# A change to a kernel

A Trainium2 kernel in Tile for eight cores. Each change is traced through the code before it is run; then its result is given, and at the end why.

## The inputs

From the reference program:

~~~python
kernel_name = 'mk_xattn_ffn_d1_seqx_r8_8928dd'
~~~

The reference program's inputs, by name, type and shape, before any split over the cores:

~~~text
x: bfloat16 [32, 128, 128]
ctx_2048: bfloat16 [32, 128, 256]
mask_BxS2_fk1: bfloat16 [32, 128]
L0_xattn_W_src: bfloat16 [256, 256]
L0_xattn_b_src: bfloat16 [256]
L0_xattn_W_tgt: bfloat16 [128, 128]
L0_xattn_b_tgt: bfloat16 [128]
L0_xattn_W_out: bfloat16 [128, 256]
L0_xattn_b_out: bfloat16 [128]
L0_ffn_gate_w: bfloat16 [8, 128]
L0_ffn_gate_b: bfloat16 [8]
L0_ffn_w0: bfloat16 [8, 256, 128]
L0_ffn_b0: bfloat16 [8, 256]
L0_ffn_w1: bfloat16 [8, 256, 128]
L0_ffn_b1: bfloat16 [8, 256]
L0_ffn_w2: bfloat16 [8, 128, 256]
L0_ffn_b2: bfloat16 [8, 128]
~~~

## The kernel

This version passes the check below.

~~~python
import contextlib
import concourse.bass as bass
import concourse.tile as tile
from concourse import mybir
from concourse.libnrt import (
    PhysicalAddress,
    get_dma_mask_from_physical,
    logical_to_physical_core_id,
)
from concourse.masks import make_identity
BF16 = mybir.dt.bfloat16
F16 = mybir.dt.float16
F32 = mybir.dt.float32
ACT = mybir.ActivationFunctionType
ALU = mybir.AluOpType
AX = mybir.AxisListType
CORES = ("core_a", "core_b", "hbm")
SHIFT = 3.5
LO, HI = 0.03125, 32768.0
NE = 8
WARM = 5
def input_shard_spec():
    return {
        "x": (CORES, None, None),
        "ctx_2048": (CORES, None, None),
        "mask_BxS2_fk1": (CORES, None),
        "L0_ffn_w0": (CORES, None, None),
        "L0_ffn_w1": (CORES, None, None),
        "L0_ffn_w2": (CORES, None, None),
        "L0_ffn_b0": (CORES, None),
        "L0_ffn_b1": (CORES, None),
    }
def kernel(tc, ins, outs):
    nc = tc.nc
    pe, dve, act, pool, sp = nc.tensor, nc.vector, nc.scalar, nc.gpsimd, nc.sync
    out = outs[0]
    x, ctxd, mask = ins["x"], ins["ctx_2048"], ins["mask_BxS2_fk1"]
    st = contextlib.ExitStack()
    with st:
        cst = st.enter_context(tc.sbuf_pool(name="cst", bufs=1))
        sb = st.enter_context(tc.sbuf_pool(name="sb", bufs=1))
        ps = st.enter_context(tc.psum_pool(name="ps", bufs=3))
        pss = st.enter_context(tc.psum_pool(name="pss", bufs=1))
        def psum(shape, dt=F32, name="pt"):
            return ps.tile(shape, dt, name=name, tag="pt")
        def bank(tag, shape, dt=F32):
            return pss.tile(shape, dt, name=tag, tag=tag)
        misc = bank("misc", [128, 512])
        wall = sb.tile([128, 8, 6, 128], F16, name="wall")
        bads = sb.tile([128, 8, 1], F32, name="bads")
        again = sb.tile([128, 8, 2, 256], BF16, name="again")
        every = sb.tile([128, 8, 2, 256], BF16, name="every")
        cc = st.enter_context(tc.collective(replica_groups=[list(range(8))], shared_outs=[wall[:], every[:], bads[:], again[:]], sems=6))
        blk = contextlib.ExitStack()
        blk.enter_context(tc.block(schedule_with_timeline_sim=True))
        marks = {}
        def mark(name, inst):
            marks[name] = inst
        def in_order(*names):
            for first, then in zip(names, names[1:]):
                tc.add_manual_dep(marks[then].ins, marks[first].ins.name, mybir.DependencyInfo(mybir.DependencyClass.NoSync, mybir.DependencyReason.DATA), reason="order")
        def stoke(n, tag, after):
            for _ in range(n):
                f = bank(tag, [128, 512])
                mm = pe.matmul(f[:], lhsT=ones2[:, 0:128], rhs=ones2[:], start=True, stop=True)
                tc.add_manual_dep(mm.ins, after.ins.name, mybir.DependencyInfo(mybir.DependencyClass.Sync, mybir.DependencyReason.DATA), reason="warm")
        xs = sb.tile([128, 2, 2, 128], BF16, name="xs")
        ctx = sb.tile([128, 4, 256], BF16, name="ctx")
        wtgt = sb.tile([128, 128], BF16, name="wtgt")
        wsrc = sb.tile([128, 2, 256], BF16, name="wsrc")
        mskr = sb.tile([128, 512], BF16, name="mskr")
        mskb = mskr[:].rearrange("c (a o p j) -> c a o j p", a=2, o=1, j=2)
        bqp = sb.tile([128, 8, 32], BF16, name="bqp")
        w1n = sb.tile([128, 2, 128], BF16, name="w1n")
        w0n = sb.tile([128, 2, 128], BF16, name="w0n")
        w2n = sb.tile([128, 256], BF16, name="w2n")
        b1c = sb.tile([128, 2], BF16, name="b1c")
        b0c = sb.tile([128, 2], BF16, name="b0c")
        wout = sb.tile([128, 256], BF16, name="wout")
        bvc = sb.tile([128, 1], BF16, name="bvc")
        boutr = sb.tile([128, 128], BF16, name="boutr")
        gbb = sb.tile([128, 8], BF16, name="gbb")
        gws = sb.tile([8, 128], BF16, name="gws")
        b2s = sb.tile([8, 128], BF16, name="b2s")
        idf = cst.tile([128, 128], F32, name="idf")
        ones = cst.tile([128, 128], BF16, name="ones")
        ones2 = cst.tile([128, 512], BF16, name="ones2")
        shf = cst.tile([128, 1], F32, name="shf")
        eps = cst.tile([128, 1], F32, name="eps")
        mhalf = cst.tile([128, 4], F32, name="mhalf")
        sel = cst.tile([128, 2, 4, 32], BF16, name="sel")
        x2f = sb.tile([128, 2, 256], F16, name="x2f")
        scr = sb.tile([128, 2], F32, name="scr")
        sp.dma_start(out=xs[:].rearrange("p a j d -> p a (j d)"),
                     in_=x[:, :, :].rearrange("b t d -> (b t) d").rearrange("(a p j) d -> p a (j d)", a=2, j=2))
        sp.dma_start(out=wsrc[:], in_=ins["L0_xattn_W_src"][:, :].rearrange("(c o) i -> o c i", c=2))
        sp.dma_start(out=ctx[:], in_=ctxd[:, :, :].rearrange("b s i -> s b i"))
        make_identity(nc, idf[:])
        dve.memset(ones2[:], 1.0)
        dve.memset(ones[:], 1.0)
        dve.memset(shf[:], -SHIFT)
        dve.memset(eps[:], 1e-5)
        dve.memset(mhalf[:], -0.5)
        dve.memset(sel[:], 0.0)
        dve.memset(bqp[:], 0.0)
        dve.memset(boutr[:], 0.0)
        gwc = sb.tile([128, 128], F32, name="gwc")
        pool.memset(gwc[:], 0.0)
        for i in range(WARM):
            pe.matmul(misc[:], lhsT=ones2[:, 0:128], rhs=ones2[:], start=True, stop=True)
        sp.dma_start(out=wtgt[:], in_=ins["L0_xattn_W_tgt"][:, :])
        mflat = mask[:, :].rearrange("b t -> (b t)")
        sp.dma_start(out=mskr[:], in_=mflat.rearrange("(o n) -> o n", o=1).to_broadcast([128, 512]))
        with nc.allow_non_contiguous_dma(reason="small vectors"):
            sp.dma_start(out=bqp[0:1, :, 0:16], in_=ins["L0_xattn_b_tgt"][:].rearrange("(o h i) -> o h i", o=1, h=8))
            sp.dma_start(out=w1n[:], in_=ins["L0_ffn_w1"][0, :, :].rearrange("(p c) d -> p c d", c=2))
            sp.dma_start(out=w0n[:], in_=ins["L0_ffn_w0"][0, :, :].rearrange("(p c) d -> p c d", c=2))
            sp.dma_start(out=w2n[:], in_=ins["L0_ffn_w2"][0, :, :])
            pool.dma_start(out=b1c[:], in_=ins["L0_ffn_b1"][0, :].rearrange("(p c) -> p c", c=2))
            pool.dma_start(out=b0c[:], in_=ins["L0_ffn_b0"][0, :].rearrange("(p c) -> p c", c=2))
            sp.dma_start(out=wout[:], in_=ins["L0_xattn_W_out"][:, :])
            pool.dma_start(out=bvc[:], in_=ins["L0_xattn_b_src"][128:256].rearrange("(o c) -> o c", c=1))
            sp.dma_start(out=boutr[0:1, :], in_=ins["L0_xattn_b_out"][:].rearrange("(o c) -> o c", o=1))
            sp.dma_start(out=gws[:], in_=ins["L0_ffn_gate_w"][:, :])
            sp.dma_start(out=gbb[:], in_=ins["L0_ffn_gate_b"][:].rearrange("(o c) -> o c", o=1).to_broadcast([128, 8]))
            sp.dma_start(out=b2s[:], in_=ins["L0_ffn_b2"][:, :])
        act.activation(scr[:, 0:1], shf[:], ACT.Exp)
        dve.tensor_copy(sel[:, :, :, 0:16], idf[:].rearrange("p (g h i) -> p g h i", g=2, h=4))
        idb = cst.tile([128, 128], BF16, name="idb")
        dve.tensor_copy(idb[:], idf[:])
        idh = cst.tile([128, 128], F16, name="idh")
        dve.tensor_copy(idh[:], idf[:])
        idh2 = cst.tile([128, 128], F16, name="idh2")
        dve.tensor_scalar(out=idh2[:], in0=idf[:], scalar1=0.5, scalar2=None, op0=ALU.mult)
        def selw(g):
            return sel[:, g].rearrange("p h i -> p (h i)")
        mvs, rs = {}, {}
        def stats1(src, pref, j):
            if j == 0:
                mvs[pref] = sb.tile([128, 2, 2], F32, name=pref + "mv")
                rs[pref] = sb.tile([128, 2, 6], F32, name=pref + "bs")
            bn = dve.bn_stats(rs[pref][:, j, :], src[:, j, :])
            mark(f"{pref}bs{j}", bn)
        def stats2(pref, root=False):
            bs, mv = rs[pref], mvs[pref]
            for j in range(2):
                dve.bn_aggr(mv[:, j, :], bs[:, j, :])
            ve = sb.tile([128, 2], F32, name=pref + "ve")
            if root:
                act.activation(ve[:], mv[:, :, 1], ACT.Sqrt, bias=eps[:, 0:1])
                r = rs[pref] = sb.tile([128, 2], F32, name=pref + "r")
                dve.reciprocal(r[:], ve[:])
                return
            mark(pref + "ve", dve.tensor_scalar(out=ve[:], in0=mv[:, :, 1], scalar1=1e-5, scalar2=None, op0=ALU.add))
            r = rs[pref] = sb.tile([128, 2], F32, name=pref + "r")
            pool.tensor_tensor(out=r[:], in0=ve[:], in1=mhalf[:, 0:2], op=ALU.pow)
        def stats(src, pref, root=False):
            for j in range(2):
                stats1(src, pref, j)
            stats2(pref, root)
        def normalize(eng, src, dst, pref):
            for j in range(2):
                nm = eng.tensor_scalar(out=dst[:, j, :], in0=src[:, j, :], scalar1=mvs[pref][:, j, 0:1], scalar2=rs[pref][:, j:j + 1], op0=ALU.subtract, op1=ALU.mult)
            if pref == "l20":
                mark("n20", nm)
        xn = sb.tile([128, 2, 2, 128], F32, name="xn")
        xh = sb.tile([128, 2, 2, 128], F16, name="xh")
        xl = sb.tile([128, 2, 2, 128], F16, name="xl")
        qT = sb.tile([128, 2, 2, 2, 128], F16, name="qT")
        kT = sb.tile([128, 2, 2, 2, 128], F16, name="kT")
        ctxT = sb.tile([128, 2, 2, 256], BF16, name="ctxT")
        wqT = sb.tile([128, 2, 128], BF16, name="wqT")
        wkT = sb.tile([128, 2, 2, 128], BF16, name="wkT")
        et = sb.tile([128, 2, 4, 2, 2, 128], F16, name="et")
        pxts, pscs = {}, {}
        def ctx_half(a, eng):
            pct = psum([128, 2, 2, 128], BF16) if a else bank("psc1", [128, 2, 2, 128], BF16)
            for ic in range(2):
                for b in range(2):
                    mm = pe.transpose(pct[:, ic, b, :], ctx[:, 2 * a + b, ic * 128:(ic + 1) * 128], idb[:])
            mark(f"ct{a}", mm)
            mark(f"ctx{a}", eng(ctxT[:, a], pct[:].rearrange("p c b s -> p c (b s)")))
        def xt_half(a, eng):
            pxt = pxts[a] = (psum([128, 256])[:] if a else misc[:, 0:256]).rearrange("p (j n) -> p j n", j=2)
            for j in range(2):
                mark(f"xt{a}", pe.transpose(pxt[:, j, :], xn[:, a, j, :], idf[:]))
            eng(xh[:, a], pxt)
        def xl_half(a):
            mark(f"xl{a}", dve.tensor_tensor(out=xl[:, a], in0=pxts[a], in1=xh[:, a], op=ALU.subtract))
        def q_half(a):
            pq = bank("psc0", [128, 2, 2, 128])
            for g in range(2):
                pe.matmul(pq[:, g], lhsT=wqT[:, g, :], rhs=xh[:, a], start=True, stop=False)
                pe.matmul(pq[:, g], lhsT=bqp[:, 4 * g:4 * g + 4, :].rearrange("o h i -> o (h i)"), rhs=ones2[:, 0:256], start=False, stop=True)
            mark(f"q{a}", dve.tensor_tensor(out=qT[:, a], in0=pq[:], in1=mskb[:, a].to_broadcast([128, 2, 2, 128]), op=ALU.mult))
        def k_half(a, eng):
            pk = psum([128, 2, 256]) if a else bank("psc3", [128, 2, 256])
            for g in range(2):
                for ic in range(2):
                    pe.matmul(pk[:, g, :], lhsT=wkT[:, ic, g, :], rhs=ctxT[:, a, ic, :], start=ic == 0, stop=ic == 1)
            mark(f"k{a}", eng(kT[:, a].rearrange("p g b s -> p g (b s)"), pk[:]))
        def score_half(a):
            psc = pscs[a] = [bank(f"psc{h}", [128, 2, 2, 128]) for h in range(4)]
            for b in range(2):
                for g in range(2):
                    for h in range(4):
                        mark(f"s{a}", pe.matmul(psc[h][:, b, g, :].rearrange("p (j t) -> p j t", j=2),
                                                lhsT=kT[32 * h:32 * h + 32, a, g, b, :],
                                                rhs=qT[32 * h:32 * h + 32, a, g, :, 64 * b:64 * b + 64],
                                                start=True, stop=True, skip_group_check=True))
        def exp_half(a):
            for h in range(4):
                act.activation(et[:, a, h].rearrange("p b g t -> p (b g t)"), pscs[a][h][:].rearrange("p b g t -> p (b g t)"), ACT.Exp, bias=shf[:, 0:1], scale=0.25)
        w1p = sb.tile([128, 2, 128], F16, name="w1p")
        w0p = sb.tile([128, 2, 128], F16, name="w0p")
        mine = sb.tile([128, 6, 128], F16, name="mine")
        def expert_fold(wp, wn, bc):
            for c in range(2):
                pool.tensor_tensor(out=wp[:, c, :], in0=wn[:, c, :], in1=wn[:, c, 127:128].to_broadcast([128, 128]), op=ALU.subtract)
            pool.tensor_copy(wp[:, :, 127], bc[:])
        def turn_w2():
            pw2 = psum([128, 2, 128], BF16)
            for c in range(2):
                pe.transpose(pw2[:, c, :], w2n[:].rearrange("p (h c) -> p c h", c=2)[:, c, :], idb[:])
            act.copy(mine[:, 4:6], pw2[:])
        def turn_w01():
            pw = psum([128, 4, 128], F16)
            for c in range(2):
                pe.transpose(pw[:, c, :], w1p[:, c, :], idh[:])
            for c in range(2):
                pe.transpose(pw[:, 2 + c, :], w0p[:, c, :], idh[:])
            dve.tensor_copy(mine[:, 0:4], pw[:])
        wvT = sb.tile([128, 2, 128], BF16, name="wvT")
        ind = sb.tile([128, 4], F32, name="ind")
        va = sb.tile([128, 4, 8, 17], F16, name="va")
        bvb = sb.tile([128, 128], BF16, name="bvb")
        woT = sb.tile([128, 2, 128], BF16, name="woT")
        gwT = sb.tile([128, 8], F32, name="gwT")
        woF = sb.tile([128, 128], F32, name="woF")
        pind = misc[:, 256:260]
        def keep_mask():
            for b in range(4):
                pe.matmul(pind[:, b:b + 1], lhsT=mskr[:, b * 128:(b + 1) * 128], rhs=idb[:, 0:1], start=True, stop=True, skip_group_check=True)
            dve.tensor_scalar(out=ind[:], in0=pind, scalar1=0.0, scalar2=None, op0=ALU.not_equal)
            pool.tensor_copy(va[:, :, :, 16], ind[:].rearrange("p (b h) -> p b h", h=1).to_broadcast([128, 4, 8]))
        def value_weights():
            pwt = psum([128, 2, 128], BF16)
            for ic in range(2):
                mm = pe.transpose(pwt[:, ic, :], wsrc[:, 1, ic * 128:(ic + 1) * 128], idb[:])
                if ic == 0:
                    mark("vw", mm)
            act.copy(wvT[:], pwt[:])
        def values():
            pv = psum([128, 4, 128])
            for b in range(4):
                for ic in range(2):
                    pe.matmul(pv[:, b, :], lhsT=ctxT[:, b // 2, ic, 128 * (b % 2):128 * (b % 2) + 128], rhs=wvT[:, ic, :], start=ic == 0, stop=ic == 1)
            mark("va", dve.tensor_tensor(out=va[:, :, :, 0:16], in0=pv[:].rearrange("p b (h i) -> p b h i", h=8),
                              in1=ind[:].rearrange("p (b h i) -> p b h i", h=1, i=1).to_broadcast([128, 4, 8, 16]), op=ALU.mult))
        def out_weights():
            pwt2 = psum([128, 2, 128], BF16)
            for ic in range(2):
                pe.transpose(pwt2[:, ic, :], wout[:, ic * 128:(ic + 1) * 128], idb[:])
            act.copy(woT[:], pwt2[:])
            pool.tensor_copy(woF[:], woT[:, 1, :])
        gsum = sb.tile([8, 1], F32, name="gsum")
        def gate_weights():
            mark("gsum", dve.reduce_sum(gsum[:], gws[:], axis=AX.X))
            dve.tensor_scalar(out=gsum[:], in0=gsum[:], scalar1=1.0 / 128, scalar2=None, op0=ALU.mult)
            dve.tensor_scalar(out=gwc[0:8, :], in0=gws[:], scalar1=gsum[:, 0:1], scalar2=None, op0=ALU.subtract)
            pgw = psum([128, 128])
            pe.transpose(pgw[:], gwc[:], idf[:])
            dve.tensor_copy(gwT[:], pgw[:, 0:8])
        rd = sb.tile([128, 2, 2, 8], F32, name="rd")
        u = sb.tile([128, 2, 2, 128], F32, name="u")
        uT = sb.tile([128, 2, 2, 128], F32, name="uT")
        x1 = sb.tile([128, 2, 2, 128], F32, name="x1")
        n2 = sb.tile([128, 2, 2, 128], F16, name="n2")
        x2T = sb.tile([128, 2, 2, 128], F32, name="x2T")
        gT = sb.tile([8, 2, 2, 128], F16, name="gT")
        gb = sb.tile([128, 2, 8, 256], F16, name="gb")
        xg = sb.tile([128, 2, 8, 256], F16, name="xg")
        lgs, tops, s12s, ges, ths, ggs = {}, {}, {}, {}, {}, {}
        dm = sb.tile([128, 2, 2, 8], F32, name="dm")
        okc = sb.tile([128, 32], BF16, name="okc")
        cnt = sb.tile([128, 1], F32, name="cnt")
        bad = sb.tile([128, 1], F32, name="bad")
        anybad = sb.tile([128, 1], mybir.dt.int32, name="anybad")
        def safe_check():
            dve.tensor_scalar(out=okc[:], in0=dm[:].rearrange("p a b h -> p (a b h)"), scalar1=HI, scalar2=None, op0=ALU.is_le)
            pf = psum([128, 32])
            pe.matmul(pf[:], lhsT=ones[:], rhs=okc[:], start=True, stop=True)
            dve.reduce_sum(cnt[:], pf[:], axis=AX.X)
            dve.tensor_scalar(out=bad[:], in0=cnt[:], scalar1=4096.0, scalar2=None, op0=ALU.not_equal)
        neg = sb.tile([128, 512], F32, name="neg")
        sm = sb.tile([128, 4, 128], F32, name="sm")
        qs = sb.tile([128, 128], F16, name="qs")
        rmx = sb.tile([128, 4], F32, name="rmx")
        ets = sb.tile([128, 4, 128], F16, name="ets")
        def true_max_half(a):
            for b in range(2):
                for g in range(2):
                    ngb = neg[:, 128 * (2 * a + b):128 * (2 * a + b) + 128].rearrange("p (h s) -> p h s", h=1)
                    dve.tensor_copy(qs[:].rearrange("c (j t) -> c j t", j=2), qT[:, a, g, :, 64 * b:64 * b + 64])
                    for h in range(4):
                        pr = bank(f"psc{h}", [128, 128])
                        pe.matmul(pr[:].rearrange("p (h s) -> p h s", h=1), lhsT=qs[32 * h:32 * h + 32, :], rhs=kT[32 * h:32 * h + 32, a, g, b, :], start=True, stop=True)
                        dve.tensor_tensor(out=sm[:, h:h + 1, :], in0=pr[:].rearrange("p (h s) -> p h s", h=1), in1=ngb, op=ALU.add)
                    dve.reduce_max(rmx[:], sm[:], axis=AX.X)
                    dve.tensor_scalar(out=rmx[:], in0=rmx[:], scalar1=-0.25, scalar2=None, op0=ALU.mult)
                    for h in range(4):
                        act.activation(ets[:, h, :], sm[:, h, :], ACT.Exp, bias=rmx[:, h:h + 1], scale=0.25)
                    prt = psum([128, 4, 128], F16)
                    for h in range(4):
                        pe.transpose(prt[:, h, :], ets[:, h, :], idh[:])
                    dve.tensor_copy(et[:, a, :, b, g, :], prt[:])
        def av_half(a, flag=True):
            pu = misc[:, 0:272].rearrange("p (b h i) -> p b h i", b=2, h=8)
            for b in range(2):
                for g in range(2):
                    for h in range(4):
                        pe.matmul(pu[:, b, g * 4 + h, :], lhsT=et[:, a, h, b, g, :], rhs=va[:, 2 * a + b, g * 4 + h, :], start=True, stop=True, skip_group_check=True)
            mark(f"rd{a}", dve.reciprocal(rd[:, a], pu[:, :, :, 16]))
            mark(f"u{a}", dve.tensor_tensor(out=u[:, a].rearrange("p b (h i) -> p (b h) i", h=8),
                              in0=pu[:, :, :, 0:16].rearrange("p b h i -> p (b h) i"),
                              in1=rd[:, a].rearrange("p b (h i) -> p (b h) i", i=1).to_broadcast([128, 16, 16]), op=ALU.mult))
            if flag:
                dve.scalar_tensor_tensor(out=dm[:, a], in0=rd[:, a], scalar=LO * HI, in1=pu[:, :, :, 16], op0=ALU.mult, op1=ALU.max)
        pos = {}
        def proj_half(a, eng):
            po = pos[a] = bank("psc2", [128, 2, 128]) if a else psum([128, 2, 128])
            for j in range(2):
                pe.matmul(po[:, j, :], lhsT=idb[:], rhs=xs[:, a, j, :], start=j == 0, stop=False, skip_group_check=True)
                pe.matmul(po[:, j, :], lhsT=bvb[:], rhs=woT[:, 1, :], start=False, stop=False, skip_group_check=True)
                pe.matmul(po[:, j, :], lhsT=ones[:], rhs=boutr[:], start=False, stop=False, skip_group_check=True)
                mm = pe.matmul(po[:, j, :], lhsT=xh[:, a, j, :], rhs=woT[:, 0, :], start=False, stop=False, skip_group_check=True)
                if j == 0:
                    mark(f"po{a}", mm)
                pe.matmul(po[:, j, :], lhsT=xl[:, a, j, :], rhs=woT[:, 0, :], start=False, stop=False, skip_group_check=True)
            put = bank("psc3", [128, 2, 128]) if a else psum([128, 2, 128])
            for b in range(2):
                pe.transpose(put[:, b, :], u[:, a, b, :], idf[:])
            mark(f"uT{a}", eng(uT[:, a].rearrange("c j (b p) -> c b j p", b=2), put[:].rearrange("c b (j p) -> c b j p", j=2)))
        def proj2_half(a):
            po = pos[a]
            for j in range(2):
                mm = pe.matmul(po[:, j, :], lhsT=uT[:, a, j, :], rhs=woF[:], start=False, stop=True, skip_group_check=True)
                if j == 0:
                    mark(f"pu{a}", mm)
        def raw_half(a, eng):
            pct = psum([128, 2, 128])
            for j in range(2):
                pe.transpose(pct[:, j, :], x1[:, a, j, :], idf[:])
            mark(f"x2T{a}", eng(x2T[:, a], pct[:]))
        def trans_half(a):
            pnt = psum([128, 2, 128], F16)
            for j in range(2):
                mark(f"tr{a}", pe.transpose(pnt[:, j, :], n2[:, a, j, :], idh[:]))
            mark(f"x2f{a}", dve.tensor_copy(x2f[0:127, a].rearrange("c (j p) -> c j p", j=2), pnt[0:127]))
        def gate_logits(a):
            pl = psum([128, 2, 8])
            for j in range(2):
                pe.matmul(pl[:, j, :], lhsT=x2T[:, a, j, :], rhs=gwT[:], start=True, stop=True)
            lg = lgs[a] = sb.tile([128, 2, 8], F32, name=f"lg{a}")
            for j in range(2):
                mark(f"lg{a}", dve.scalar_tensor_tensor(out=lg[:, j, :], in0=pl[:, j, :], scalar=rs[f"l2{a}"][:, j:j + 1], in1=gbb[:], op0=ALU.mult, op1=ALU.add))
        def gate_top(a):
            lg = lgs[a]
            top = tops[a] = sb.tile([128, 2, 8], F32, name=f"top{a}")
            for j in range(2):
                dve.max(top[:, j, :], lg[:, j, :])
        def gate_sum(a):
            lg, top = lgs[a], tops[a]
            s12 = s12s[a] = sb.tile([128, 2, 1], F32, name=f"s12{a}")
            dve.tensor_tensor(out=s12[:], in0=top[:, :, 0:1], in1=top[:, :, 1:2], op=ALU.add)
            ge = ges[a] = sb.tile([128, 2, 8], F32, name=f"ge{a}")
            dve.tensor_tensor(out=ge[:], in0=lg[:], in1=top[:, :, 1:2].to_broadcast([128, 2, 8]), op=ALU.is_ge)
        def gate_tanh(a):
            lg = lgs[a]
            ce = sb.tile([128, 2, 8], F32, name=f"ce{a}")
            mark(f"ce{a}", dve.scalar_tensor_tensor(out=ce[:], in0=s12s[a][:].to_broadcast([128, 2, 8]), scalar=-0.5, in1=lg[:], op0=ALU.mult, op1=ALU.add))
            th = ths[a] = sb.tile([128, 2, 8], F32, name=f"th{a}")
            act.activation(th[:], ce[:], ACT.Tanh)
        def gate2_half(a):
            gg = ggs[a] = sb.tile([128, 2, 8], F16, name=f"gg{a}")
            mark(f"gg{a}", dve.scalar_tensor_tensor(out=gg[:], in0=ths[a][:], scalar=1.0, in1=ges[a][:], op0=ALU.add, op1=ALU.mult))
        def weigh(a, ep, eng):
            mark(f"w{a}{ep}", eng.tensor_tensor(
                out=xg[:, a, 2 * ep:2 * ep + 2], in0=gb[:, a, 2 * ep:2 * ep + 2],
                in1=x2f[:, a].rearrange("c (e n) -> c e n", e=1).to_broadcast([128, 2, 256]), op=ALU.mult))
        def spread(a, ep, eng):
            gg = ggs[a]
            pg = psum([128, 2, 2, 128]) if a or ep > 1 else bank(f"psc{3 - ep}", [128, 2, 2, 128])
            for i in range(2):
                for j in range(2):
                    pe.matmul(pg[:, i, j, :], lhsT=gg[:, j, 2 * ep + i:2 * ep + i + 1].to_broadcast([128, 128]), rhs=idh2[:], start=True, stop=True)
            act.copy(gb[:, a, 2 * ep:2 * ep + 2].rearrange("p e (j n) -> p e j n", j=2), pg[:])
            weigh(a, ep, eng)
        rows = [nc.dram_tensor(f"gate_rows{a}", [8, 256], F16) for a in range(2)]
        def deal(a, e0):
            sp.dma_start(out=rows[a][:, :], in_=gT[:, a].rearrange("e j n -> e (j n)"))
            sp.dma_start(out=gb[:, a, e0:8], in_=rows[a][e0:8, :].rearrange("(o e) n -> o e n", o=1).to_broadcast([128, 8 - e0, 256]))
        def gtrans(a):
            pgt = psum([8, 2, 128], F16)
            for j in range(2):
                pe.transpose(pgt[:, j, :], ggs[a][:, j, :], idh[:])
            mark(f"gT{a}", dve.tensor_scalar(out=gT[:, a], in0=pgt[:], scalar1=0.5, scalar2=None, op0=ALU.mult))
        y = sb.tile([128, 2, 2, 128], BF16, name="y")
        sl = sb.tile([128, 2, 8, 512], F16, name="sl")
        ag = sb.tile([128, 2, 8, 2, 256], F16, name="ag")
        paccs = {}
        def up(a, e):
            p1 = bank(f"psc{e % 2}", [128, 512])
            for c in range(2):
                pe.matmul(p1[:, c * 256:(c + 1) * 256], lhsT=wall[:, e, c, :], rhs=x2f[:, a], start=True, stop=True)
            act.activation(sl[:, a, e, :], p1[:], ACT.Silu)
        p0s = sb.tile([128, 8, 512], F16, name="p0s")
        def gated(a, e, tag=None, split=False):
            p0 = psum([128, 512]) if tag == "pt" else bank(tag or f"psc{2 + e % 2}", [128, 512])
            for c in range(2):
                pe.matmul(p0[:, c * 256:(c + 1) * 256], lhsT=wall[:, e, 2 + c, :], rhs=xg[:, a, e, :], start=True, stop=True)
            if split:
                act.copy(p0s[:, e, :], p0[:])
            mark(f"ag{a}{e}", dve.tensor_tensor(out=ag[:, a, e].rearrange("p c n -> p (c n)"), in0=p0s[:, e, :] if split else p0[:], in1=sl[:, a, e, :], op=ALU.mult))
        def down(a, e):
            if e == 7:
                for j in range(2):
                    pe.matmul(paccs[a][:, j, :], lhsT=gT[:, a, j, :], rhs=b2s[:], start=False, stop=False, skip_group_check=True)
            if e == 0:
                paccs[a] = misc[:, 0:256].rearrange("p (j n) -> p j n", j=2)
            for c in range(2):
                for j in range(2):
                    pe.matmul(paccs[a][:, j, :], lhsT=ag[:, a, e, c, j * 128:(j + 1) * 128], rhs=wall[:, e, 4 + c, :], start=e == 0 and c == 0 and j == 0, stop=e == 7 and c == 1, skip_group_check=True)
        def finish_half(a):
            dve.tensor_tensor(out=y[:, a], in0=paccs[a], in1=x1[:, a], op=ALU.add)
        stats(xs[:, 0], "l10")
        normalize(dve, xs[:, 0], xn[:, 0], "l10")
        pwk = bank("psc0", [128, 2, 2, 128])
        for ic in range(2):
            for g in range(2):
                pe.matmul(pwk[:, ic, g, :], lhsT=wsrc[:, 0, ic * 128:(ic + 1) * 128], rhs=selw(g), start=True, stop=True)
        act.copy(wkT[:], pwk[:])
        ctx_half(0, dve.tensor_copy)
        xt_half(0, act.copy)
        pwq = bank("psc2", [128, 2, 128])
        for g in range(2):
            pe.matmul(pwq[:, g, :], lhsT=wtgt[:], rhs=selw(g), start=True, stop=True)
        act.copy(wqT[:], pwq[:])
        k_half(0, act.copy)
        q_half(0)
        stats(xs[:, 1], "l11")
        expert_fold(w1p, w1n, b1c)
        expert_fold(w0p, w0n, b0c)
        value_weights()
        score_half(0)
        exp_half(0)
        normalize(dve, xs[:, 1], xn[:, 1], "l11")
        ctx_half(1, dve.tensor_copy)
        turn_w2()
        keep_mask()
        out_weights()
        xt_half(1, dve.tensor_copy)
        turn_w01()
        pool.tensor_copy(bvb[:], bvc[:, 0:1].to_broadcast([128, 128]))
        pool.memset(x2f[:], 1.0)
        blk.close()
        inc = cc.remote_dma_broadcast_einops(wall[:].rearrange("p r c d -> p r (c d)"), mine[:].rearrange("p c d -> p (c d)"), remote_sem=cc.sems[0], repeat="R p f -> S p R f")
        cc.wait_inc(cc.sems[0], inc, acquire=[wall[:]])
        blk.enter_context(tc.block(schedule_with_timeline_sim=True))
        values()
        k_half(1, dve.tensor_copy)
        q_half(1)
        score_half(1)
        exp_half(1)
        xl_half(0)
        av_half(0)
        xl_half(1)
        act.activation(scr[:, 1:2], et[:, 1, 3, 1, 1, 127:128], ACT.Silu)
        proj_half(0, dve.tensor_copy)
        proj2_half(0)
        av_half(1)
        proj_half(1, act.copy)
        gate_weights()
        stats(pos[0], "l20")
        mark("x10", dve.tensor_copy(x1[:, 0], pos[0][:]))
        raw_half(0, act.copy)
        stoke(1, "psc0", marks["x10"])
        gate_logits(0)
        normalize(dve, x1[:, 0], n2[:, 0], "l20")
        trans_half(0)
        stoke(2, "psc1", marks["lg0"])
        gate_top(0)
        gate_sum(0)
        gate_tanh(0)
        gate2_half(0)
        proj2_half(1)
        stats(pos[1], "l21")
        act.copy(x1[:, 1], pos[1][:])
        raw_half(1, act.copy)
        normalize(dve, x1[:, 1], n2[:, 1], "l21")
        spread(0, 0, dve)
        up(0, 0)
        spread(0, 1, dve)
        up(0, 1)
        gtrans(0)
        deal(0, 4)
        trans_half(1)
        gate_logits(1)
        gate_top(1)
        gate_sum(1)
        gate_tanh(1)
        gate2_half(1)
        gtrans(1)
        deal(1, 4)
        spread(1, 0, pool)
        spread(1, 1, pool)
        up(0, 2)
        gated(0, 0, "psc3")
        up(0, 3)
        gated(0, 1, "psc2")
        up(0, 4)
        down(0, 0)
        gated(0, 2)
        up(0, 5)
        down(0, 1)
        gated(0, 3)
        up(0, 6)
        down(0, 2)
        weigh(0, 2, dve)
        weigh(0, 3, pool)
        up(0, 7)
        down(0, 3)
        gated(0, 4)
        up(1, 0)
        safe_check()
        for e in range(5, 8):
            gated(0, e)
            up(1, e - 4)
            down(0, e - 1)
        up(1, 4)
        weigh(1, 2, pool)
        weigh(1, 3, pool)
        gated(1, 0)
        down(0, 7)
        up(1, 5)
        gated(1, 1, "psc3", split=True)
        finish_half(0)
        up(1, 6)
        up(1, 7)
        for e in range(2, 8):
            gated(1, e, ("pt", "psc2", "psc3", "psc0", "psc1", "pt")[e - 2], split=e in (3, 5))
            down(1, e - 2)
        down(1, 6)
        down(1, 7)
        finish_half(1)
        in_order("xl0", "va", "k1", "q1", "u0", "xl1")
        in_order("uT0", "gsum")
        in_order("s1", "po0")
        in_order("l20ve", "rd1")
        in_order("l20ve", "x10")
        in_order("l10ve", "l11bs0")
        in_order("l10ve", "l11bs1")
        in_order("x10", "x2f0")
        in_order("n20", "lg0")
        in_order("ctx1", "q0")
        in_order("tr0", "pu1")
        in_order("ag01", "lg1")
        in_order("ce1", "ag02")
        in_order("gg1", "gT1", "ag03")
        in_order(*[f"ag1{e}" for e in range(8)])
        in_order("w02", "ag03")
        blk.close()
        inc = cc.remote_dma_broadcast_einops(bads[:], bad[:], remote_sem=cc.sems[3], repeat="R p f -> S p R f")
        cc.wait_inc(cc.sems[3], inc, acquire=[bads[:]])
        orow = out[:, :, :].rearrange("b t d -> (b t) d").rearrange("(r a p j) d -> p r a (j d)", r=8, a=2, j=2)
        def gather(slot, dst, eng, engines):
            for arm in tc.SwitchCoreId(engines, n=256):
                rank = arm.logical % 8
                p0id = logical_to_physical_core_id(arm.logical - rank, arm.node_id_4, trn_type="TRN2")
                pa = PhysicalAddress.from_phys(p0id, node_id=arm.node_id_4)
                m = get_dma_mask_from_physical(int(arm) % 128, p0id)
                if rank:
                    for a in range(2):
                        cc.remote_dma(dst[:, rank, a, :], y[:, a].rearrange("p j d -> p (j d)"), remote_sem=cc.sems[slot + a], pid=pa.pnc, routing_id=pa.rid, dma_engine_mask=m)
                else:
                    tot = 0
                    for r in range(1, 8):
                        pr = logical_to_physical_core_id(arm.logical + r, arm.node_id_4, trn_type="TRN2")
                        tot += bin(get_dma_mask_from_physical(pr, p0id)).count("1")
                    cc.wait_entry_barrier(synchronizes=[dst[:]])
                    for a in range(2):
                        cc.wait_inc(cc.sems[slot + a], tot, acquire=[dst[:, :, a, :]])
                    for a in range(2):
                        eng.dma_start(out=orow[:, 0, a, :], in_=y[:, a].rearrange("p j d -> p (j d)"))
                        eng.dma_start(out=orow[:, 1:8, a, :], in_=dst[:, 1:8, a, :])
        gather(1, every, sp, [mybir.EngineType.Pool, mybir.EngineType.SP])
        dve.reduce_max(anybad[:], bads[:].rearrange("p r o -> p (r o)"), axis=AX.X)
        flag = nc.values_load(anybad[0:1, 0:1], engines=(mybir.EngineType.Pool, mybir.EngineType.Activation, mybir.EngineType.PE, mybir.EngineType.DVE))
        with tc.If(flag != 0, preferred_fallthrough_block=False):
            dve.tensor_scalar(out=neg[:], in0=mskr[:], scalar1=0.0, scalar2=-1e30, op0=ALU.is_equal, op1=ALU.mult)
            for a in range(2):
                true_max_half(a)
                av_half(a, False)
                proj_half(a, dve.tensor_copy)
                proj2_half(a)
                stats(pos[a], f"l2{a}")
                act.copy(x1[:, a], pos[a][:])
                raw_half(a, act.copy)
                normalize(dve, x1[:, a], n2[:, a], f"l2{a}")
                trans_half(a)
                gate_logits(a)
                gate_top(a)
                gate_sum(a)
                gate_tanh(a)
                gate2_half(a)
                gtrans(a)
                for e in range(8):
                    if e % 2 == 0:
                        spread(a, e // 2, dve)
                    up(a, e)
                    gated(a, e)
                    down(a, e)
                finish_half(a)
            gather(4, again, pool, [mybir.EngineType.Pool])
~~~

## The check

Each version is built for the chip and then run in the instruction-level simulator with its race detector on. The run must end, and the outputs must be finite and agree with the reference within bounds. A version can fail by a data race, a semaphore race, a deadlock, NaN or inf, wrong values, a read of memory that it has not written, or a refusal by the build. The simulator fills memory that was never written with NaN and refuses most reads of bytes that still belong to an earlier tile. Tile gives a tile its slot at its first write; tiles of one tag take their slots in the order in which the code first writes them, while other ready work may be reordered; a deadlock over slots is found when the kernel is built.

## Change 1, to the kernel above

~~~diff
--- before.py
+++ after.py
@@ -558,11 +558,11 @@
         in_order("s1", "po0")
         in_order("l20ve", "rd1")
         in_order("l20ve", "x10")
+        in_order("xt0", "ct1", "vw")
         in_order("l10ve", "l11bs0")
         in_order("l10ve", "l11bs1")
         in_order("x10", "x2f0")
         in_order("n20", "lg0")
-        in_order("ctx1", "q0")
         in_order("tr0", "pu1")
         in_order("ag01", "lg1")
         in_order("ce1", "ag02")
~~~

### Trace

1. The diff has two hunks, both in the ordering calls before the second `blk.close()`.
   - Added: `in_order("xt0", "ct1", "vw")`. This makes two NoSync edges between TensorE transposes. They write `misc` (xt0), the pool tag "pt" tile `pct` of `ctx_half(1)` (ct1) and the "pt" tile `pwt` of `value_weights` (vw).
   - Removed: `in_order("ctx1", "q0")`. This was one NoSync edge between two VectorE instructions, the copy into `ctxT[:, 1]` and the multiply into `qT[:, 0]`.
   No shape, index or semaphore argument changes.

2. Direction of the added edges. `in_order` runs `for first, then in zip(names, names[1:])` and calls `tc.add_manual_dep(marks[then].ins, marks[first].ins.name, ...)`, so `then` comes after `first`. Trip one puts ct1 after xt0. Trip two, the last, puts vw after ct1.

3. Which instructions hold these names?
   - xt0: `mark(f"xt{a}", pe.transpose(pxt[:, j, :], ...))` runs for j=0 and j=1 and the second overwrites the first, so xt0 is the j=1 transpose into `misc[:, 0:256]`.
   - ct1: `mark(f"ct{a}", mm)` stands after the double loop, so it names the fourth transpose of `ctx_half(1)` (ic=1, b=1).
   - vw: `if ic == 0: mark("vw", mm)`, so it names the first of two transposes in `value_weights`, which is also the first write of `pwt`.
   All three names exist before the call, so there is no KeyError.

4. Does xt0 before ct1 close a loop? `xt_half(0)` reads `xn[:, 0]` and `idf` and writes `misc`. Its inputs come from `stats(xs[:, 0], "l10")` and `normalize`, neither of which needs ctx half 1. The code also writes `xt_half(0)` before `ctx_half(1)`. This edge is harmless.

5. Does ct1 before vw close a loop through data? `ctx_half(1)` reads `ctx` and `idb`. `value_weights` reads `wsrc[:, 1]` and `idb`. Neither reads the other's result, so there is no cycle by data alone.

6. Does it close a loop through slots? `psum` gives every tile `tag="pt"` from a pool with `bufs=3`. The "pt" tiles in the code's order for the first block follow.
   - `ctx_half(0)` takes `bank("psc1", ...)`, `xt_half(0)` takes `misc` and `k_half(0)` takes `bank("psc3", ...)`, so none of these is "pt".
   - First "pt" tile: `pwt` of `value_weights()`.
   - `score_half(0)` uses psc0 to psc3.
   - Second: `pct` of `ctx_half(1)`, since `psum(...) if a` is taken at a=1.
   - Third `pw2`, fourth `pwt2`, fifth `pxt` of `xt_half(1)`, sixth `pw`.
   Tile makes tiles of one tag get their first write in the code's order. So vw, the first write of `pwt`, must come before the first write of `pct`, the transpose at ic=0, b=0.

7. Combining these: vw precedes the first transpose of `pct`. That transpose belongs to the same tile and queue as ct1, the fourth, which cannot be reached while `pct` has no slot. The new edge says that vw waits for ct1. The chain is vw, then `pct` first write, then ct1, then vw. Three slots being free does not help, because the obstacle is the order of first writes and not a shortage of slots.

8. Could the edge be void because the first block is closed before `in_order` runs? Scheduling takes place on leaving the TileContext, after the whole kernel is traced, and `in_order("l10ve", "l11bs0")` likewise names first-block instructions after that close. No printed line drops the edge. How `tc.block` treats a late edge internally is not printed.

9. The removed edge. `ctx1` copies `pct` into `ctxT[:, 1]`, while `q0` reads `pq`, `mskb` and writes `qT[:, 0]`. They share no bytes. The edge was NoSync and ordered only VectorE issue. The readers of `qT` and `ctxT` keep their tracked dependences, so removal exposes no race. Nor does it break the cycle of step 7, since neither q0 nor ctx1 lies on it.

10. The cycle is independent of input values and of timing: it stands on every schedule, and the build meets it before any simulation. The other places (steps 4, 5, 9) are clean. The forecast is a deadlock over the first writes of tag "pt", between `pwt` and `pct`. The remaining doubt is whether the late edge binds.

Verdict before the run: it deadlocks (chance of passing: 9 in 100).

### Result

The version deadlocked.

~~~text
concourse.bass_interp.DeadlockException: Deadlock detected!
Core 0, ins I-288, InstMatmult from kernel.py::249 deadlocked waiting for instruction I-321, InstMatmult from kernel.py::180 to start in instruction I-288
Core 0, ins I-289, InstMatmult from kernel.py::249 deadlocked waiting for instruction I-288, InstMatmult from kernel.py::249 to start in instruction I-289
Core 0, ins I-290, InstTensorCopy from kernel.py::252 deadlocked waiting for instruction I-289, InstMatmult from kernel.py::249 to complete in instruction I-290
Core 0, ins I-290, InstTensorCopy from kernel.py::252 deadlocked waiting for instruction I-288, InstMatmult from kernel.py::249 to complete in instruction I-290
Core 0, ins I-318, InstMatmult from kernel.py::180 deadlocked waiting for instruction I-288, InstMatmult from kernel.py::249 to start in instruction I-318
Core 0, ins I-319, InstMatmult from kernel.py::180 deadlocked waiting for instruction I-288, InstMatmult from kernel.py::249 to start in instruction I-319
Core 0, ins I-319, InstMatmult from kernel.py::180 deadlocked waiting for instruction I-318, InstMatmult from kernel.py::180 to start in instruction I-319
Core 0, ins I-320, InstMatmult from kernel.py::180 deadlocked waiting for instruction I-319, InstMatmult from kernel.py::180 to start in instruction I-320
Core 0, ins I-320, InstMatmult from kernel.py::180 deadlocked waiting for instruction I-318, InstMatmult from concourse/kernel
~~~

## Trying a fix

Step 7 found it. I-288 (line 249, vw) waits for I-321 (line 180, ct1), while I-318, the first write of `pct`, waits for I-288. I-290 (line 252) waits for its transposes. The last message line is cut. `value_weights()` must follow `ctx_half(1, ...)` in the code.

~~~diff
--- before.py
+++ after.py
@@ -452,9 +452,9 @@
         expert_fold(w1p, w1n, b1c)
         expert_fold(w0p, w0n, b0c)
-        value_weights()
         score_half(0)
         exp_half(0)
         normalize(dve, xs[:, 1], xn[:, 1], "l11")
         ctx_half(1, dve.tensor_copy)
+        value_weights()
         turn_w2()
         keep_mask()
~~~

With `pct` first and `pwt` second among the "pt" tiles, slot order agrees with xt0, ct1, vw, and all three edges stay. The first three tiles fit the three slots, and `pw2`, `pwt2`, `pxt` and `pw` keep their order. `wvT` is still written before `values()`. Neither transpose group needs the other's result. The remaining risk is a second fault hidden by the deadlock, perhaps from the removed VectorE edge, though it protected no shared bytes. Chance of passing: 90 in 100.

The patched version passed the check.

The pass confirms that moving `value_weights()` behind `ctx_half(1, ...)` cures the fault for the check; the patched version was not run on a chip. The added call stays whole; `pwt`, which the tag order used to put ahead of `pct`, now comes after it. The cause's "must follow" holds only while the ct1 to vw edge is kept. The forecast's "all three edges stay" is false: `in_order("xt0", "ct1", "vw")` makes two.

## Why change 1 failed

The check states the deciding rule: tiles of one tag are first written in the order in which the code writes them, so a manual edge that makes the first write of an earlier tile wait for any write of a later one closes a cycle, however many slots are free. Here `vw` is the first write of `pwt`, and `ct1` is the fourth write of the later `pct`. Before the change no `in_order` call named `ct1` or `vw`. Nothing then opposed the tag order in which `value_weights()` came ahead of `ctx_half(1, dve.tensor_copy)`.

On a chip. The build stops while the instructions are being ordered, so no program exists and nothing reaches a chip.

The trace in hindsight. The cause was reached by the right path. Step 7 decided it, resting on step 6's list of the "pt" tiles, which recounts correctly.

Step 1 is false in "The diff has two hunks": there is one hunk, `@@ -558,11 +558,11 @@`, holding one added and one removed line.

Step 8 left open whether the late edge binds; the result settles it, because `vw` does wait for `ct1`. Step 9's claim that removing `in_order("ctx1", "q0")` exposes no race was not tested by the first run, which stopped while ordering. The patched version still lacks that line and passed with the race detector on, which agrees with step 9.

To carry over. When a manual ordering edge is added between instructions that write tiles of one tag, compare its direction with the order in which the code first writes those tiles. An edge pointing the other way can close a cycle even with slots free.
